# A change to a kernel

A Trainium2 kernel in raw Bass. Each change is traced through the code before it is run; then its result is given, and at the end why.

## The inputs

From the reference program:

~~~python
kernel_name = 'mk_gps_d1_gnn_r8_198a88'
~~~

The reference program's inputs, by name, type and shape:

~~~text
x: float32 [6250, 256]
src: int32 [206250]
dst: int32 [206250]
edge_attr_16: float32 [206250, 16]
L0_gnn_W1: float32 [256, 256]
L0_gnn_b1: float32 [256]
L0_gnn_W2: float32 [256, 256]
L0_gnn_b2: float32 [256]
L0_gnn_eps: float32 [1]
L0_mix_Wq: float32 [256, 256]
L0_mix_Wkv: float32 [512, 256]
L0_mix_Wproj: float32 [256, 256]
L0_mix_bproj: float32 [256]
L0_ffn_W_ih: float32 [1024, 256]
L0_ffn_W_hh: float32 [1024, 256]
L0_ffn_b_ih: float32 [1024]
L0_ffn_b_hh: float32 [1024]
L0_ffn_W_lin: float32 [2, 256]
L0_ffn_b_lin: float32 [2]
L0_ffn_fw_att: float32 [1, 256]
L0_ffn_bw_att: float32 [1, 256]
~~~

## The kernel

This version passes the check below. Parts that the changes do not touch are left out, as marked.

~~~python
from contextlib import ExitStack
import concourse.bass as bass
from concourse import mybir
F32 = mybir.dt.float32
BF16 = mybir.dt.bfloat16
I32 = mybir.dt.int32
ALU = mybir.AluOpType
ACT = mybir.ActivationFunctionType
AX = mybir.AxisListType.X
ds = bass.ds
P = 128
N, D = 6250, 256
E = 206250
TP = 125
NT = N // TP
BN = 250
NB = N // BN
EPS = 1e-5
XCH = 5
XT = NT // XCH
EB = 2048
EJ = EB // P
NS = -(-E // EB)
ETAIL = E - (NS - 1) * EB
WIN = 128
WSHIFT = 7
G4 = 4 * D
LS = 50
CH = N // LS
HC = 2 * CH
TOL2 = float(2.0 ** -16) ** 2
COUNT_FROM_ONE = ("m_mm", "pj_ps", "step_done", "pool_tick", "xt_A", "xt_agg", "pj_act", "h_v", "so_act", "k_v", "q_v",
                  "mix_st", "pass_mm", "pre_st0", "pre_st1", "hh_v")
BIG = 12800
def build(nc, a, out):
    x, src, dst = a["x"], a["src"], a["dst"]
    xn_d = nc.dram_tensor("xn_rows", (N + 1, D), F32).ap()
    mix_d = nc.dram_tensor("x_plus_mix", (NB, P, 2 * BN), F32).ap()
    pre_d = nc.dram_tensor("gates_of_x", (LS, P, 4 * HC), F32).ap()
    win_d = nc.dram_tensor("windows", (NS, 2), I32).ap()
    with ExitStack() as ctx:
        def sb(name, cols, dt=F32, parts=P):
            return ctx.enter_context(nc.sbuf_tensor(name, [parts, cols], dt))
        def sem(name):
            return ctx.enter_context(nc.semaphore(name))
# ... lines 46 to 56 left out
        hs = bufB[:, 0:(LS + 1) * HC].rearrange("p (t c j) -> p t c j", c=2, j=CH)
# ... lines 58 to 68 left out
        wihv, whhv = (w[:, :].rearrange("p (k o) -> p k o", k=2) for w in (wih, whh))
# ... lines 70 to 79 left out
        ones = sb("ones", P)
# ... lines 81 to 99 left out
        tick = sb("tick", 32)
        ctxb = sb("ctxb", 2 * P)[:, :].rearrange("p (a n) -> p a n", a=2)
        ksb = sb("ksb", 2 * P)[:, :].rearrange("p (a n) -> p a n", a=2)
        worst, good, flag = sb("worst", 1), sb("good", 1), sb("flag", 1, I32)
# ... lines 104 to 120 left out
        tg_c = [scr[:, 512 * v:512 * v + 2 * HC].rearrange("p (a n) -> p a n", a=2) for v in (0, 1)]
        s_if = scr[:, 1024:1024 + 2 * HC].rearrange("p (a n) -> p a n", a=2)
        s_o, th = scr[:, 1536:1536 + HC], scr[:, 1536 + HC:1536 + 2 * HC]
        prod = scr[:, 2048:2048 + 2 * HC].rearrange("p (a n) -> p a n", a=2)
        init_c = scr[:, 2560:2560 + HC].rearrange("p (c j) -> p c j", c=2)
        h_low = scr[:, 2816:2816 + HC].bitcast(BF16).rearrange("p (u c j) -> p u c j", u=2, c=2)
        pre_kept = [[w[:, 0:2 * HC].rearrange("p (g n) -> p g n", g=2) for w in pair] for pair in ((wq, wk), (wv, wp))]
        dif = src_buf[:, G4:G4 + 4 * (CH - 1)].bitcast(F32).rearrange("p (a j) -> p a j", a=4)
        lg0, gsel = [scr[:, v * BN:(v + 1) * BN] for v in range(2)], scr[:, 512:512 + BN]
        suf, res = part[2:4], part[4:6]
        outs = [w[0:TP, :].rearrange("p (t d) -> p t d", d=D) for w in (wq, wk)]
        psum = ctx.enter_context(nc.psum_tensor("psum", [P, 8, 512], F32))
        def half(t, m):
            return t[:, :, m * CH:(m + 1) * CH]
        def half_gates(u, m, pair):
            return psum[:, 4 * u + 2 * pair + m, 0:HC].rearrange("p (g j) -> p g j", g=2)
        def fill_to(u, pair):
            return psum[:, 4 * u + 2 * pair:4 * u + 2 * pair + 2, 0:HC].rearrange("p m (g j) -> p m g j", g=2)
        def bank(b, c=2, w=BN, parts=P):
            return psum[0:parts, b, 0:c * w].rearrange("p (c n) -> p c n", c=c)
        S = {n: sem(n) for n in (
            "ld_edges", "ld_w", "ld_w12", "ld_small", "ld_bias", "src_filled", "ident_ok", "const_ok", "const_v",
            "edge_v", "rel_ok", "win_st", "win_ok", "tr_ps", "tr_sb", "ln_v", "ln_std", "ln_r", "std_act", "eps_v", "xn_ok", "xn_st", "filled",
            "bias_v", "bias_mv", "agg_zero",
            "idx_ok", "pool_tick", "gat0", "gat1", "oh_ok", "pass_mm", "agg_v", "step_done",
            "xr_ld0", "xr_ld1", "xt_ps", "xt_agg", "xt_slot", "xt_A", "k_ps", "k_neg", "k_act", "q_neg", "k_v", "m_mm",
            "ctx_sb", "ctx_z", "ctx_ps", "ctx_v",
            "q_ps", "q_act", "q_v", "nd_ps", "nd_v", "pj_ps", "pj_act", "mix_st", "x2_ld0", "x2_ld1",
            "y1_ps", "y1_act", "mx_ld0", "mx_ld1", "y2_ps", "x1_v", "mean_ps", "xc_v", "sq_act", "var_ps", "var_v", "xs_v",
            "st_v", "g_mm", "i_mm", "f_mm", "o_mm", "si_act", "sf_act", "so_act", "prod_v", "c_v", "th_act", "h_v",
            "sw_d", "sw_v", "cnt_mm", "cnt_z", "flag_v", "w_low", "pre_mm", "kept_v", "pre_st0", "pre_st1", "pre_ld0", "pre_ld1",
            "hif_mm", "hgo_mm", "htg_act", "hc_v", "hth_act", "hh_v", "fill_a", "fill_d",
            "pe_swept", "lin_v", "lg_mm", "lg_act", "lg_g", "lg_v", "cum_v", "suf_act", "t_v", "out_mm", "out_act", "out_st0", "out_st1")}
        ld_x = [sem(f"ld_x{q}") for q in range(XCH)]
        groups = []
        for g in range(EJ // 4):
            groups.append(([dst_f[:, (4 * g + j) * P:(4 * g + j + 1) * P] for j in range(4)], NS,
                           relT[:, 4 * g:4 * g + 4, :], "edge"))
# ... lines 159 to 169 left out
        def gnn_schedule(e, step):
            with e.Fori(0, NT // 2) as i:
                for u in range(2):
                    step(2 * i + u, u, "tile", 2 * i + u)
            step(None, None, "context", None)
            with e.Fori(0, (NB - 1) // 2) as i:
                for v in range(2):
                    step(NT + 4 * i + 2 * v, 0, "block", 2 * i + v, v)
                    step(NT + 4 * i + 2 * v + 1, 1, None, None)
            step(NT + 2 * NB - 2, 0, "block", NB - 1, 0)
            for s in range(NT + 2 * NB - 1, NS):
                step(s, s % 2, None, None)
        GATE_ORDER = (2, 0, 1, 3)
        HALF_ORDER = (0, 1, 2, 3)
        def skewed(e, iteration, stages):
            first = stages + 1
            for i in range(first):
                iteration(i, i % 2)
            pairs = (NB - first) // 2
            with e.Fori(0, pairs) as r:
                for u in range(2):
                    iteration(first + 2 * r + u, (first + u) % 2, inner=True)
            for i in range(first + 2 * pairs, NB + stages - 1):
                iteration(i, i % 2)
# ... lines 194 to 222 left out
            def step(s, u, what, b, v=0):
                if what == "tile":
                    sp.wait_ge(S["m_mm"], 1 + b)
                    sp.dma_start(xr_s[u], xn_d[ds(b * TP, TP), :]).then_inc(S[f"xr_ld{u}"], 16)
                if what == "block":
                    sp.wait_ge(S["pj_ps"], 1 + b)
                    sp.dma_start(x2[v],
                                 x[ds(b * BN, BN), :].rearrange("(t p) d -> p t d", p=TP)).then_inc(S[f"x2_ld{v}"], 16)
                    sp.wait_ge(S["pj_act"], 1 + b + 1)
                    sp.dma_start(mix_d[ds(b, 1), :, :].rearrange("b p n -> p (b n)"),
                                 mixo[:, :]).then_inc(S["mix_st"], 16)
# ... lines 234 to 238 left out
            def tail(i, par, inner=False):
                if inner or i < NB:
                    if inner or i >= 2:
                        sp.wait_ge(S["x1_v"], 2 * (i - 1))
                    sp.dma_start(mixi[par], mix_d[ds(i, 1), :, :].rearrange("b p (c n) -> p (b c) n", c=2)).then_inc(S[f"mx_ld{par}"], 16)
# ... lines 244 to 254 left out
            def store(i, par):
                sp.wait_ge(S["out_act"], i + 1)
                sp.dma_start(out[ds(i * BN, BN), :].rearrange("(t p) d -> p t d", p=TP), outs[par]).then_inc(S[f"out_st{par}"], 16)
# ... lines 258 to 294 left out
            def step(s, u, what, b, v=0):
                if what == "context":
                    return
                first = isinstance(s, int) and s < 2
                if not first:
                    pool.wait_ge(S["step_done"], 1 + s)
                pool.wait_ge(S["pool_tick"], 1 + s)
                pool.tensor_copy(idx[:, u, :], srcT[:, :, ds(s, 1)].rearrange("p j s -> p (j s)")).then_inc(S["idx_ok"], 1)
                pool.wait_ge(S["idx_ok"], s + 1)
                pool.tensor_tensor(tick[0:1, 0:1], ones[0:1, 0:1], ones[0:1, 0:1], ALU.add
                                   ).then_inc(S["pool_tick"], 1)
                for j in range(EJ):
                    pool.indirect_dma_start(out=gath[:, u, j, :], out_offset=None, in_=xn_d,
                                            in_offset=bass.IndirectOffsetOnAxis(ap=idx[:, u, j:j + 1], axis=0)
                                            ).then_inc(S[f"gat{u}"], 16)
# ... lines 310 to 314 left out
        def _(pe):
# ... lines 316 to 440 left out
            def gate_bank(u, m):
                return psum[:, 4 * u + m // 2, (m % 2) * CH:(m % 2 + 1) * CH]
            def project(t, u):
                for g in GATE_ORDER:
                    mm(psum[:, 4 * u + g, 0:HC], bias24[:, :], sel24[:, g * HC:(g + 1) * HC],
                       start=True, stop=False, skip_group_check=True)
                    for m in (2 * g, 2 * g + 1):
                        for c in range(2):
                            last = mm(gate_bank(u, m), wihv[:, c, m * P:(m + 1) * P],
                                      ls_in[:, ds(t, 1), c, :].rearrange("p t j -> p (t j)"),
                                      start=False, stop=False, skip_group_check=True)
                    last.then_inc(S["pre_mm"], 1)
            def recur(weights, h, u, gates, done):
                for m in gates:
                    for c in range(2):
                        last = mm(gate_bank(u, m), weights[c][:, m * P:(m + 1) * P], h[c],
                                  start=False, stop=(c == 1), skip_group_check=True)
                last.then_inc(done, 1)
            def first_step(t, u):
                h = [h_low[:, u, c, :] for c in range(2)]
                pe.wait_ge(S["h_v"], 1 + t)
                pe.wait_ge(S["kept_v"], 4 * t + 1)
                recur(whb, h, u, (4, 5), S["g_mm"])
                pe.wait_ge(S["kept_v"], 4 * t + 2)
                recur(whb, h, u, (0, 1), S["i_mm"])
                pe.wait_ge(S["kept_v"], 4 * t + 3)
                recur(whb, h, u, (2, 3), S["f_mm"])
                pe.wait_ge(S["kept_v"], 4 * t + 4)
                recur(whb, h, u, (6, 7), S["o_mm"])
                pe.wait_ge(S["so_act"], 1 + t)
# ... lines 471 to 474 left out
                    first_step(2 * i + u, u)
                    project(2 * i + u + 1, 1 - u)
            first_step(LS - 2, 0)
            project(LS - 1, 1)
            first_step(LS - 1, 1)
            pe.wait_ge(S["st_v"], 7)
            def half_mm(u, m, gate, k, h):
                slot = {0: (1, 0), 1: (1, 1), 2: (0, 0), 3: (0, 1)}[gate]
                return mm(half_gates(u, m, slot[0])[:, slot[1], :], whhv[:, k, (2 * gate + m) * P:(2 * gate + m + 1) * P], h,
                          start=False, stop=(k == 1), skip_group_check=True)
            def time_step(done, t, u):
                h = [hs[:, ds(t, 1), c, :].rearrange("p t j -> p (t j)") for c in range(2)]
                pe.wait_ge(S["fill_a"], done + 1)
                pe.wait_ge(S["fill_d"], done + 1)
                pe.wait_ge(S["hh_v"], 2 * done + 1)
                for g in HALF_ORDER:
                    half_mm(u, 0, g, 0, h[0])
                for g in HALF_ORDER[0:2]:
                    half_mm(u, 1, g, 0, h[0])
                pe.wait_ge(S["hh_v"], 2 * done + 2)
                half_mm(u, 0, 0, 1, h[1])
                half_mm(u, 0, 1, 1, h[1]).then_inc(S["hif_mm"], 1)
                half_mm(u, 0, 2, 1, h[1])
                half_mm(u, 0, 3, 1, h[1]).then_inc(S["hgo_mm"], 1)
                for g in HALF_ORDER[2:4]:
                    half_mm(u, 1, g, 0, h[0])
                half_mm(u, 1, 0, 1, h[1])
                half_mm(u, 1, 1, 1, h[1]).then_inc(S["hif_mm"], 1)
                half_mm(u, 1, 2, 1, h[1])
                half_mm(u, 1, 3, 1, h[1]).then_inc(S["hgo_mm"], 1)
            k_r_, go = pe.alloc_register("pe_sweeps"), pe.alloc_register("pe_go")
            pe.reg_mov(k_r_, 0)
            pe.reg_mov(go, CH)
            with pe.While(lambda: pe.snap(go) > pe.snap(k_r_)):
                kv = pe.snap(k_r_)
                base = pe.snap(kv * LS)
                with pe.Fori(0, LS // 2) as i:
                    for u in range(2):
                        time_step(pe.snap(base + 2 * i + u), 2 * i + u, u)
                pe.wait_ge(S["sw_v"], kv + 1)
                pe.wait_ge(S["cnt_z"], kv + 1)
                mm(psum[0:1, 6, 400:401], good[:, :], ones[:, 0:1], start=False, stop=True,
                   skip_group_check=True).then_inc(S["cnt_mm"], 1)
                pe.wait_ge(S["flag_v"], kv + 1)
                pe.reg_add(k_r_, kv, 1)
                pe.reg_mov(go, pe.value_load(flag[0:1, 0:1], min_val=0, max_val=CH))
            mm(psum[0:1, 5, 0:1], ones[:, 0:1], ones[:, 0:1], start=True, stop=True).then_inc(S["pe_swept"], 1)
            pe.wait_ge(S["lin_v"], 1)
            def logits(i, par, first):
                if not first:
                    pe.wait_ge(S["lg_g"], i - 1)
                for l in range(2):
                    for k in range(2):
                        last = mm(psum[:, 6 + par, l * BN:(l + 1) * BN], lin_rep[:, 2 * l + k, :],
                                  hs[:, ds(2 * i + 1, 2), k, :], start=(k == 0), stop=(k == 1))
                last.then_inc(S["lg_mm"], 1)
# ... lines 531 to 536 left out
            def rows(i, par, first):
                pe.wait_ge(S["t_v"], 4 * i + 4)
                if not first:
                    pe.wait_ge(S["out_act"], i - 1)
                for t in range(2):
                    for c in range(2):
                        last = pe.transpose(psum[0:TP, par, t * D + c * P:t * D + (c + 1) * P],
                                            res[par][:, c, t * TP:(t + 1) * TP], ident[:, :])
                last.then_inc(S["out_mm"], 1)
# ... lines 546 to 552 left out
        def _(act):
            fn = act.activation
            act.wait_ge(S["eps_v"], 1)
            for n, (blocks, rows, to, kind) in enumerate(groups):
# ... lines 557 to 561 left out
                act.wait_ge(S["tr_ps"], n + 1)
                fn(to, psum[:, 4 + n % 4, :].rearrange("p (j n) -> p j n", j=4)[:, :, 0:rows], ACT.Copy).then_inc(S["tr_sb"], 1)
            act.wait_ge(S["ld_small"], 128)
            def elu_parts(e, r, z, negated, done, b):
                fn(e, z, ACT.Relu, scale=-1.0).then_inc(S[negated], 1)
                fn(r, z, ACT.Relu)
                act.wait_ge(S[negated], b + 1)
                fn(e, e, ACT.Exp, scale=-1.0).then_inc(S[done], 1)
            def step(s, u, what, b, v=0):
                if what == "tile":
                    act.wait_ge(S["xt_ps"], b + 1)
                    act.wait_ge(S["xt_agg"], 1 + b)
                    fn(xt_s[u], bank(2 + u, 2, TP), ACT.Copy).then_inc(S["xt_slot"], 1)
                    act.wait_ge(S["xt_slot"], b + 1)
                    fn(xnT[:, :, ds(b * TP, TP)], xt_s[u], ACT.Copy).then_inc(S["xt_A"], 1)
                    act.wait_ge(S["k_ps"], b + 1)
                    act.wait_ge(S["k_v"], 1 + b)
                    elu_parts(k_e, k_r, psum[0:TP, 4 + u, 0:D], "k_neg", "k_act", b)
                if what == "block":
                    act.wait_ge(S["q_ps"], b + 1)
                    act.wait_ge(S["q_v"], 1 + b)
                    elu_parts(part[0], part[1], bank(2), "q_neg", "q_act", b)
                    act.wait_ge(S["pj_ps"], 1 + b + 1)
                    act.wait_ge(S["mix_st"], 1 + b * 16)
                    for m in range(2):
                        last = fn(mixo[:, m * BN:(m + 1) * BN], bank(5)[:, m, :], ACT.Identity, bias=bpc[:, m:m + 1])
                    last.then_inc(S["pj_act"], 1)
            gnn_schedule(act, step)
            def tail(i, par, inner=False):
                ok = lambda s: inner or 0 <= i - s < NB
                if ok(0):
# ... lines 593 to 595 left out
                    for m in range(2):
                        fn(y1[par][:, m, :], bank(par)[:, m, :], ACT.Relu, bias=b1c[:, m:m + 1]).then_inc(S["y1_act"], 1)
                if ok(2):
                    b, q = i - 2, par
                    act.wait_ge(S["xc_v"], b + 1)
                    if inner or b >= 2:
                        act.wait_ge(S["var_ps"], b - 1)
                    fn(sq[q], xc[q], ACT.Square).then_inc(S["sq_act"], 1)
                if ok(3):
                    b, q = i - 3, 1 - par
                    act.wait_ge(S["var_ps"], b + 1)
                    if inner or b >= 2:
                        act.wait_ge(S["var_v"], b - 1)
                    fn(sd[q], psum[:, 6 + q, 0:BN], ACT.Sqrt, bias=eps_ln[:, :]).then_inc(S["std_act"], 1)
            skewed(act, tail, 4)
            act.wait_ge(S["st_v"], 4)
            def time_step(now, u):
                act.wait_ge(S["g_mm"], now)
                fn(tg_c[u][:, 0, :], psum[:, 4 * u + 2, 0:HC], ACT.Tanh)
                act.wait_ge(S["i_mm"], now)
                fn(s_if[:, 0, :], psum[:, 4 * u, 0:HC], ACT.Sigmoid).then_inc(S["si_act"], 1)
                act.wait_ge(S["f_mm"], now)
                fn(s_if[:, 1, :], psum[:, 4 * u + 1, 0:HC], ACT.Sigmoid).then_inc(S["sf_act"], 1)
                act.wait_ge(S["o_mm"], now)
                fn(s_o[:, :], psum[:, 4 * u + 3, 0:HC], ACT.Sigmoid).then_inc(S["so_act"], 1)
                act.wait_ge(S["c_v"], now)
                fn(th[:, :], tg_c[1 - u][:, 1, :], ACT.Tanh).then_inc(S["th_act"], 1)
            with act.Fori(0, LS // 2) as i:
                for u in range(2):
                    time_step(act.snap(2 * i + u + 1), u)
            for v in range(2):
                act.wait_ge(S[f"pre_st{v}"], 1 + 16 * (LS // 2 - 1))
            act.wait_ge(S["kept_v"], 4 * LS)
            def fill(u, gates):
                fn(fill_to(u, 0), gates[1].rearrange("p g (m j) -> p m g j", m=2), ACT.Copy).then_inc(S["fill_a"], 1)
            def half_gates_out(done, u, m):
                n = 2 * done + m + 1
                act.wait_ge(S["hif_mm"], n)
                fn(half(s_if, m), half_gates(u, m, 1), ACT.Sigmoid)
                act.wait_ge(S["hgo_mm"], n)
                fn(tg_c[u][:, 0, m * CH:(m + 1) * CH], half_gates(u, m, 0)[:, 0, :], ACT.Tanh).then_inc(S["htg_act"], 1)
                fn(s_o[:, m * CH:(m + 1) * CH], half_gates(u, m, 0)[:, 1, :], ACT.Sigmoid)
            def half_cell(done, u, m):
                act.wait_ge(S["hc_v"], 2 * done + m + 1)
                fn(th[:, m * CH:(m + 1) * CH], tg_c[1 - u][:, 1, m * CH:(m + 1) * CH], ACT.Tanh).then_inc(S["hth_act"], 1)
            def sweep_step(done, u):
                for m in range(2):
                    half_gates_out(done, u, m)
                    half_cell(done, u, m)
            def fetch(done, t, u):
                act.wait_ge(S["fill_a"], done + 1)
                act.wait_ge(S["fill_d"], done + 1)
                act.dma_start(pre_in[u].rearrange("p g n -> p (g n)"),
                              pre_d[ds(t + 2, 1), :, :].rearrange("t p n -> (t p) n")).then_inc(S[f"pre_ld{u}"], 16)
            kept = [[w[:, :, :] for w in pre_kept[v]] for v in range(2)]
# ... lines 651 to 655 left out
            with act.While(lambda: act.snap(go) > act.snap(k_r_)):
# ... lines 657 to 662 left out
                with act.Fori(0, LS // 2 - 2) as i:
                    for u in (1, 0):
                        t = 2 * i + 2 - u
                        done = act.snap(base + t)
                        fetch(done, t, u)
                        act.wait_ge(S[f"pre_ld{1 - u}"], 16 * (before + i) + 16)
                        act.wait_ge(S["hth_act"], 2 * done)
                        fill(1 - u, loaded[1 - u])
                        sweep_step(done, u)
                done = act.snap(base + LS - 3)
                fetch(done, LS - 3, 1)
                act.wait_ge(S["pre_ld0"], 16 * before + 16 * (LS // 2 - 1))
                act.wait_ge(S["hth_act"], 2 * done)
                fill(0, loaded[0])
                sweep_step(done, 1)
                done = act.snap(base + LS - 2)
                act.wait_ge(S["pre_ld1"], 16 * before + 16 * (LS // 2 - 1))
                act.wait_ge(S["hth_act"], 2 * done)
                fill(1, loaded[1])
                sweep_step(done, 0)
                done = act.snap(base + LS - 1)
                act.wait_ge(S["hth_act"], 2 * done)
                fill(0, kept[0])
                sweep_step(done, 1)
                act.wait_ge(S["flag_v"], kv + 1)
                act.reg_add(k_r_, kv, 1)
                act.reg_mov(go, act.value_load(flag[0:1, 0:1], min_val=0, max_val=CH))
            def logits(i, par, first):
                act.wait_ge(S["lg_mm"], i + 1)
                if not first:
                    act.wait_ge(S["lg_g"], i - 1)
                fn(lg0[par], psum[:, 6 + par, 0:BN], ACT.Identity, bias=blc[:, 0:1]).then_inc(S["lg_act"], 1)
            logits(0, 0, True)
            logits(1, 1, True)
# ... lines 697 to 701 left out
            def suffix(i, par):
                if not isinstance(i, int) or i >= 2:
                    act.wait_ge(S["t_v"], 4 * i - 4)
                for c in range(2):
                    last = fn(suf[par][:, c, :], cum[:, c, ds(i * BN + 1, BN)], ACT.Identity, bias=tbw[:, c:c + 1],
                              scale=nbw[:, c:c + 1])
                last.then_inc(S["suf_act"], 1)
            def rows_out(i, par):
                act.wait_ge(S["out_mm"], i + 1)
                if not isinstance(i, int) or i >= 2:
                    act.wait_ge(S[f"out_st{par}"], 8 * (i - par))
                fn(outs[par], psum[0:TP, par, :].rearrange("p (t d) -> p t d", t=2), ACT.Copy).then_inc(S["out_act"], 1)
            suffix(0, 0)
            for i in (1, 2):
# ... lines 716 to 721 left out
            rows_out(NB - 1, (NB - 1) % 2)
        @block.vector
        def _(dve):
            tt, ts, stt = dve.tensor_tensor, dve.tensor_scalar, dve.scalar_tensor_tensor
            dve.memset(eps_ln[:, :], EPS).then_inc(S["eps_v"], 1)
            for c, n in enumerate(COUNT_FROM_ONE, 8):
                dve.memset(tick[0:1, c:c + 1], 0.0).then_inc(S[n], 2 if n == "hh_v" else 1)
            dve.memset(src_i[96:NS, :], N).then_inc(S["src_filled"], 1)
            dve.memset(ident[:, :], 0.0).then_inc(S["filled"], 1)
            dve.memset(sel24[0:8, :], 0.0).then_inc(S["filled"], 1)
            dve.memset(ones[:, :], 1.0)
            dve.memset(zrow, 0.0).then_inc(S["filled"], 1)
            dve.wait_ge(S["ld_edges"], 80)
# ... lines 735 to 739 left out
            dve.tensor_copy(win_i[0:NS, 0:1], mn[0:NS, :]).then_inc(S["edge_v"], 1)
            tt(win_i[0:NS, 2:3], mx[0:NS, :], mn[0:NS, :], ALU.subtract).then_inc(S["edge_v"], 1)
            dve.wait_ge(S["edge_v"], 4)
            ts(win_i[0:NS, 3:4], win_i[0:NS, 2:3], WSHIFT, None, ALU.arith_shift_right).then_inc(S["edge_v"], 1)
            ts(dst_f, dst_f, mn[0:NS, 0:1], None, ALU.subtract).then_inc(S["rel_ok"], 1)
            dve.wait_ge(S["edge_v"], 5)
            ts(win_i[0:NS, 1:2], win_i[0:NS, 3:4], 1.0, None, ALU.add).then_inc(S["edge_v"], 1)
            dve.tensor_copy(src_f, src_i).then_inc(S["rel_ok"], 1)
            def row_stats(q):
                dve.wait_ge(ld_x[q], 16)
                for t in range(XT):
                    last = dve.bn_stats(stats[0:TP, 6 * t:6 * t + 6], x_rows[:, q * XT + t, :])
                last.then_inc(S["ln_v"], 1)
                dve.wait_ge(S["ln_v"], 2 * q + 1)
                for t in range(XT):
                    last = dve.bn_aggr(mv[q % 2][0:TP, 2 * t:2 * t + 2], stats[0:TP, 6 * t:6 * t + 6])
                last.then_inc(S["ln_v"], 1)
                dve.wait_ge(S["ln_v"], 2 * q + 2)
            def row_norm(q):
                dve.wait_ge(S["ln_std"], q + 1)
                dve.reciprocal(rstd[q % 2][0:TP, :], rstd[q % 2][0:TP, :]).then_inc(S["ln_r"], 1)
                dve.wait_ge(S["ln_r"], q + 1)
                for t in range(XT):
                    last = ts(x_rows[:, q * XT + t, :], x_rows[:, q * XT + t, :], mv[q % 2][0:TP, 2 * t:2 * t + 1],
                              rstd[q % 2][0:TP, t:t + 1], ALU.subtract, ALU.mult)
                last.then_inc(S["xn_ok"], 1)
                dve.wait_ge(S["xn_ok"], q + 1)
# ... lines 767 to 798 left out
            def step(s, u, what, b, v=0):
                if what == "context":
                    dve.wait_ge(S["m_mm"], 1 + NT)
                    dve.tensor_copy(MT[:, :], psum[:, 6, :]).then_inc(S["ctx_sb"], 1)
                    dve.tensor_copy(ksum[:, :], psum[:, 7, 0:D]).then_inc(S["ctx_sb"], 1)
                    dve.memset(ctxb[:, :, :], 0.0).then_inc(S["ctx_z"], 1)
                    dve.memset(ksb[:, :, :], 0.0).then_inc(S["ctx_z"], 1)
                    dve.wait_ge(S["ctx_z"], 2)
                    dve.wait_ge(S["ctx_ps"], 1)
                    for h in range(2):
                        for g in range(4):
                            q = slice(32 * g, 32 * g + 32)
                            dve.tensor_copy(ctxb[q, h, q], psum[q, 2, h * P + 32 * g:h * P + 32 * g + 32])
                            last = dve.tensor_copy(ksb[q, h, q], psum[q, 3, h * P + 32 * g:h * P + 32 * g + 32])
                    last.then_inc(S["ctx_v"], 1)
                    return
                base = dve.value_load(win_row[0:1, ds(s * 2, 1)], min_val=0, max_val=N - 1)
                n = dve.value_load(win_row[0:1, ds(s * 2 + 1, 1)], min_val=1, max_val=NT)
                p0 = dve.snap(passes)
                with dve.Fori(0, n) as k:
                    dve.wait_ge(S["pass_mm"], 1 + p0 + k)
                    stt(onehot, relT[:, :, ds(s, 1)].broadcast_to([P, EJ, WIN]), pass_off[:, ds(k, 1)],
                        iota_f[:, :].unsqueeze(1).broadcast_to([P, EJ, WIN]), ALU.subtract, ALU.is_equal).then_inc(S["oh_ok"], 1)
                    dve.wait_ge(S["pass_mm"], 1 + p0 + k + 1)
                    at = nc.s_assert_within(base + k * WIN, 0, N - 1,
                                            skip_runtime_bounds_check_because="it is at most the largest of dst")
                    w = agg[:, :, ds(at, WIN)]
                    tt(w, psum[:, 0, 0:2 * WIN].rearrange("p (c w) -> p c w", c=2), w, ALU.add).then_inc(S["agg_v"], 1)
                    dve.wait_ge(S["agg_v"], p0 + k + 1)
                dve.reg_add(passes, p0, n)
                dve.wait_ge(S["step_done"], 1 + s + 1)
                dve.memset(tick[0:1, 2:3], 0.0).then_inc(S["step_done"], 1)
                if what == "tile":
                    dve.wait_ge(S["xt_slot"], b + 1)
                    w = agg[:, :, ds(b * TP, TP)]
                    stt(w, xt_s[u], eps1, w, ALU.mult, ALU.add).then_inc(S["xt_agg"], 1)
                    dve.wait_ge(S["k_act"], b + 1)
                    tt(k_s[u], k_e, k_r, ALU.add).then_inc(S["k_v"], 1)
                    dve.wait_ge(S["xt_agg"], 1 + b + 2)
                if what == "block":
                    dve.wait_ge(S["q_act"], b + 1)
                    dve.wait_ge(S["mix_st"], 1 + b * 16)
                    tt(part[2], part[0], part[1], ALU.add).then_inc(S["q_v"], 1)
                    dve.wait_ge(S["nd_ps"], b + 1)
                    ts(rec, bank(4), 1e-6, None, ALU.max).then_inc(S["nd_v"], 1)
                    dve.wait_ge(S["nd_v"], 3 * b + 1)
                    dve.reciprocal(rec, rec).then_inc(S["nd_v"], 1)
                    dve.wait_ge(S["nd_v"], 3 * b + 2)
                    tt(part[3], bank(3), rec, ALU.mult).then_inc(S["nd_v"], 1)
# ... lines 848 to 880 left out
            dve.wait_ge(S["y1_ps"], NB)
            dve.memset(hs[:, 0, :, :], 0.0).then_inc(S["st_v"], 1)
            dve.wait_ge(S["xs_v"], NB)
            dve.wait_ge(S["var_ps"], NB)
            dve.wait_ge(S["var_ps"], NB)
            dve.memset(init_c[:, :, :], 0.0).then_inc(S["st_v"], 1)
            dve.memset(tg_c[0][:, 1, :], 0.0).then_inc(S["st_v"], 1)
            dve.memset(h_low[:, 0, :, :], 0.0).then_inc(S["st_v"], 1)
            dve.wait_ge(S["st_v"], 4)
            def time_step(now, u, h, gate_o, tanh_c):
                dve.wait_ge(S["si_act"], now)
                tt(prod[:, 0, :], s_if[:, 0, :], tg_c[u][:, 0, :], ALU.mult)
                dve.wait_ge(S["sf_act"], now)
                tt(prod[:, 1, :], s_if[:, 1, :], tg_c[u][:, 1, :], ALU.mult).then_inc(S["prod_v"], 1)
                dve.wait_ge(S["prod_v"], now)
                tt(tg_c[1 - u][:, 1, :], prod[:, 0, :], prod[:, 1, :], ALU.add).then_inc(S["c_v"], 1)
                dve.wait_ge(S["th_act"], now)
                tt(h, gate_o, tanh_c, ALU.mult).then_inc(S["h_v"], 1)
            def keep(t, u, to):
                for j, g in enumerate(GATE_ORDER):
                    dve.wait_ge(S["pre_mm"], 4 * t + j + 1)
                    dve.tensor_copy(to[g], psum[:, 4 * u + g, 0:HC]).then_inc(S["kept_v"], 1)
            def first_step(t, u):
                time_step(t + 1, u, h_low[:, 1 - u, :, :].rearrange("p c j -> p (c j)"), s_o[:, :], th[:, :])
# ... lines 905 to 914 left out
            with dve.Fori(2, LS // 2) as i:
                for v in range(2):
                    dve.wait_ge(S[f"pre_st{v}"], 1 + 16 * (i - 1))
                    keep(2 * i + v, v, to_store[v])
                    first_step(2 * i + v, v)
            dve.wait_ge(S["h_v"], 1 + LS)
            cN = tg_c[0][:, 1, :].rearrange("p (c j) -> p c j", c=2)
            dve.tensor_copy(init_c[:, :, 1:CH], cN[:, :, 0:CH - 1]).then_inc(S["st_v"], 1)
            dve.tensor_copy(hs[:, 0, :, 1:CH], h_low[:, 0, :, 0:CH - 1]).then_inc(S["st_v"], 1)
            dve.wait_ge(S["st_v"], 6)
            dve.tensor_copy(cN, init_c[:, :, :]).then_inc(S["st_v"], 1)
            dve.wait_ge(S["st_v"], 7)
            for v in range(2):
                dve.wait_ge(S[f"pre_st{v}"], 1 + 16 * (LS // 2 - 1))
            def fill(u, gates):
                dve.tensor_copy(fill_to(u, 1), gates[0].rearrange("p g (m j) -> p m g j", m=2)).then_inc(S["fill_d"], 1)
            def half_step(done, t, u, m):
                n = 2 * done + m + 1
                cut = slice(m * CH, (m + 1) * CH)
                dve.wait_ge(S["htg_act"], n)
                tt(half(prod, m), half(s_if, m), half(tg_c[u], m), ALU.mult).then_inc(S["prod_v"], 1)
                dve.wait_ge(S["prod_v"], LS + n)
                tt(tg_c[1 - u][:, 1, cut], prod[:, 0, cut], prod[:, 1, cut], ALU.add).then_inc(S["hc_v"], 1)
                dve.wait_ge(S["hth_act"], n)
                tt(hs[:, ds(t + 1, 1), m, :].rearrange("p t j -> p (t j)"), s_o[:, cut], th[:, cut], ALU.mult).then_inc(S["hh_v"], 1)
            def sweep_step(done, t, u):
                half_step(done, t, u, 0)
                half_step(done, t, u, 1)
            kept = [[w[:, :, :] for w in pre_kept[v]] for v in range(2)]
            loaded = [[pre_in[v][:, 0:2, :], pre_in[v][:, 2:4, :]] for v in range(2)]
            fill(0, kept[0])
            dve.memset(psum[0:1, 6, 400:401], 0.0).then_inc(S["cnt_z"], 1)
            k_r_, go = dve.alloc_register("dve_sweeps"), dve.alloc_register("dve_go")
            dve.reg_mov(k_r_, 0)
            dve.reg_mov(go, CH)
            with dve.While(lambda: dve.snap(go) > dve.snap(k_r_)):
                kv = dve.snap(k_r_)
                base = dve.snap(kv * LS)
# ... lines 953 to 957 left out
                        t = 2 * i + 2 - u
                        dve.wait_ge(S[f"pre_ld{1 - u}"], 16 * (before + i) + 16)
                        fill(1 - u, loaded[1 - u])
                        sweep_step(dve.snap(base + t), t, u)
                fill(0, kept[0])
                sweep_step(dve.snap(base + LS - 1), LS - 1, 1)
                dve.wait_ge(S["hh_v"], 2 * base + (2 + 2 * LS))
                cN = tg_c[0][:, 1, :].rearrange("p (c j) -> p c j", c=2)
                tt(dif[:, 0:2, :], hs[:, LS, :, 0:CH - 1], hs[:, 0, :, 1:CH], ALU.subtract)
                tt(dif[:, 2:4, :], cN[:, :, 0:CH - 1], init_c[:, :, 1:CH], ALU.subtract).then_inc(S["sw_d"], 1)
                dve.wait_ge(S["sw_d"], kv * 6 + 1)
                tt(dif[:, :, :], dif[:, :, :], dif[:, :, :], ALU.mult).then_inc(S["sw_d"], 1)
                dve.tensor_copy(init_c[:, :, 1:CH], cN[:, :, 0:CH - 1]).then_inc(S["sw_d"], 1)
                dve.tensor_copy(hs[:, 0, :, 1:CH], hs[:, LS, :, 0:CH - 1]).then_inc(S["sw_d"], 1)
                dve.wait_ge(S["sw_d"], kv * 6 + 4)
                dve.tensor_reduce(worst[:, :], dif[:, :, :].rearrange("p a j -> p (a j)"), AX, ALU.max).then_inc(S["sw_d"], 1)
                dve.tensor_copy(cN, init_c[:, :, :]).then_inc(S["sw_d"], 1)
                dve.wait_ge(S["sw_d"], kv * 6 + 6)
                ts(good[:, :], worst[:, :], TOL2, None, ALU.is_le).then_inc(S["sw_v"], 1)
                dve.wait_ge(S["cnt_mm"], kv + 1)
                ts(flag[0:1, :], psum[0:1, 6, 400:401], P - 0.5, float(CH), ALU.is_lt, ALU.mult).then_inc(S["flag_v"], 1)
                dve.wait_ge(S["flag_v"], kv + 1)
                dve.memset(psum[0:1, 6, 400:401], 0.0).then_inc(S["cnt_z"], 1)
                dve.reg_add(k_r_, kv, 1)
                dve.reg_mov(go, dve.value_load(flag[0:1, 0:1], min_val=0, max_val=CH))
            dve.wait_ge(S["pe_swept"], 1)
            dve.tensor_copy(lin_rep, lin_c[:, :].unsqueeze(2).broadcast_to([P, 4, P])).then_inc(S["lin_v"], 1)
            dve.memset(cum[:, :, 0:1], 0.0).then_inc(S["cum_v"], 1)
            def gate(i, par, first):
                dve.wait_ge(S["lg_act"], i + 1)
                stt(gsel[:, :], psum[:, 6 + par, BN:2 * BN], blc[:, 1:2], lg0[par], ALU.add, ALU.is_gt).then_inc(S["lg_g"], 1)
                dve.wait_ge(S["lg_g"], i + 1)
                for c in range(2):
                    last = tt(cum[:, c, 1:N + 1].rearrange("p (j t) -> p t j", t=LS)[:, ds(2 * i, 2), :],
                              hs[:, ds(2 * i + 1, 2), c, :], gsel[:, :].rearrange("p (t j) -> p t j", t=2), ALU.mult)
                last.then_inc(S["lg_v"], 1)
                dve.wait_ge(S["lg_v"], i + 1)
# ... lines 995 to 998 left out
            for c in range(2):
                dve.tensor_tensor_scan(cum[:, c, 1:N + 1], ones[:, 0:1].broadcast_to([P, N]), cum[:, c, 1:N + 1], 0.0,
                                       ALU.mult, ALU.add).then_inc(S["cum_v"], 1)
            dve.wait_ge(S["cum_v"], 3)
            for c in range(2):
                ts(tbw[:, c:c + 1], cum[:, c, N:N + 1], bwc[:, c:c + 1], None, ALU.mult).then_inc(S["cum_v"], 1)
            def results(i, par, first):
                if not first:
# ... lines 1007 to 1013 left out
                for c in range(2):
                    stt(res[par][:, c, :], cum[:, c, ds(i * BN, BN)], fwc[:, c:c + 1], res[par][:, c, :],
                        ALU.mult, ALU.add).then_inc(S["t_v"], 1)
                dve.wait_ge(S["t_v"], 4 * i + 3)
                dve.wait_ge(S["suf_act"], i + 1)
                tt(res[par], res[par], suf[par], ALU.add).then_inc(S["t_v"], 1)
            results(0, 0, True)
            results(1, 1, True)
# ... lines 1022 to 1025 left out
_INS = ["x", "src", "dst", "L0_gnn_W1", "L0_gnn_b1", "L0_gnn_W2", "L0_gnn_b2", "L0_gnn_eps",
        "L0_mix_Wq", "L0_mix_Wkv", "L0_mix_Wproj", "L0_mix_bproj", "L0_ffn_W_ih", "L0_ffn_W_hh", "L0_ffn_b_ih",
        "L0_ffn_b_hh", "L0_ffn_W_lin", "L0_ffn_b_lin", "L0_ffn_fw_att", "L0_ffn_bw_att"]
def kernel(**inputs):
# ... lines 1030 to 1035 left out
    for name in _INS:
        v = _np.ascontiguousarray(inputs[name])
        arrays[f"in_{name}_dram"] = v
        aps[name] = nc.dram_tensor(f"in_{name}_dram", v.shape, _mybir.dt.from_np(v.dtype), kind="ExternalInput").ap()
    out = nc.dram_tensor("out_0_dram", (N, D), _mybir.dt.float32, kind="ExternalOutput").ap()
# ... lines 1041 to 1044 left out
~~~

## The check

Each version is built for the chip and then run in the instruction-level simulator with its race detector on. The run must end, and the outputs must be finite and agree with the reference within bounds. A version can fail by a data race, a semaphore race, a deadlock, NaN or inf, wrong values, a read of memory that it has not written, or a refusal by the build. The simulator fills memory that was never written with NaN and refuses most reads of bytes that still belong to an earlier tile.

## Change 1, to the kernel above

~~~diff
--- before.py
+++ after.py
@@ -30,7 +30,7 @@
 HC = 2 * CH
 TOL2 = float(2.0 ** -16) ** 2
 COUNT_FROM_ONE = ("m_mm", "pj_ps", "step_done", "pool_tick", "xt_A", "xt_agg", "pj_act", "h_v", "so_act", "k_v", "q_v",
-                  "mix_st", "pass_mm", "pre_st0", "pre_st1", "hh_v")
+                  "mix_st", "pass_mm", "pre_st0", "pre_st1")
 BIG = 12800
 def build(nc, a, out):
     x, src, dst = a["x"], a["src"], a["dst"]
@@ -130,12 +130,8 @@
         suf, res = part[2:4], part[4:6]
         outs = [w[0:TP, :].rearrange("p (t d) -> p t d", d=D) for w in (wq, wk)]
         psum = ctx.enter_context(nc.psum_tensor("psum", [P, 8, 512], F32))
-        def half(t, m):
-            return t[:, :, m * CH:(m + 1) * CH]
-        def half_gates(u, m, pair):
-            return psum[:, 4 * u + 2 * pair + m, 0:HC].rearrange("p (g j) -> p g j", g=2)
         def fill_to(u, pair):
-            return psum[:, 4 * u + 2 * pair:4 * u + 2 * pair + 2, 0:HC].rearrange("p m (g j) -> p m g j", g=2)
+            return psum[:, 4 * u + 2 - 2 * pair:4 * u + 4 - 2 * pair, 0:HC]
         def bank(b, c=2, w=BN, parts=P):
             return psum[0:parts, b, 0:c * w].rearrange("p (c n) -> p c n", c=c)
         S = {n: sem(n) for n in (
@@ -149,7 +145,7 @@
             "y1_ps", "y1_act", "mx_ld0", "mx_ld1", "y2_ps", "x1_v", "mean_ps", "xc_v", "sq_act", "var_ps", "var_v", "xs_v",
             "st_v", "g_mm", "i_mm", "f_mm", "o_mm", "si_act", "sf_act", "so_act", "prod_v", "c_v", "th_act", "h_v",
             "sw_d", "sw_v", "cnt_mm", "cnt_z", "flag_v", "w_low", "pre_mm", "kept_v", "pre_st0", "pre_st1", "pre_ld0", "pre_ld1",
-            "hif_mm", "hgo_mm", "htg_act", "hc_v", "hth_act", "hh_v", "fill_a", "fill_d",
+            "fill_a", "fill_d",
             "pe_swept", "lin_v", "lg_mm", "lg_act", "lg_g", "lg_v", "cum_v", "suf_act", "t_v", "out_mm", "out_act", "out_st0", "out_st1")}
         ld_x = [sem(f"ld_x{q}") for q in range(XCH)]
         groups = []
@@ -180,7 +176,6 @@
             for s in range(NT + 2 * NB - 1, NS):
                 step(s, s % 2, None, None)
         GATE_ORDER = (2, 0, 1, 3)
-        HALF_ORDER = (0, 1, 2, 3)
         def skewed(e, iteration, stages):
             first = stages + 1
             for i in range(first):
@@ -478,42 +473,28 @@
             project(LS - 1, 1)
             first_step(LS - 1, 1)
             pe.wait_ge(S["st_v"], 7)
-            def half_mm(u, m, gate, k, h):
-                slot = {0: (1, 0), 1: (1, 1), 2: (0, 0), 3: (0, 1)}[gate]
-                return mm(half_gates(u, m, slot[0])[:, slot[1], :], whhv[:, k, (2 * gate + m) * P:(2 * gate + m + 1) * P], h,
-                          start=False, stop=(k == 1), skip_group_check=True)
             def time_step(done, t, u):
                 h = [hs[:, ds(t, 1), c, :].rearrange("p t j -> p (t j)") for c in range(2)]
-                pe.wait_ge(S["fill_a"], done + 1)
-                pe.wait_ge(S["fill_d"], done + 1)
-                pe.wait_ge(S["hh_v"], 2 * done + 1)
-                for g in HALF_ORDER:
-                    half_mm(u, 0, g, 0, h[0])
-                for g in HALF_ORDER[0:2]:
-                    half_mm(u, 1, g, 0, h[0])
-                pe.wait_ge(S["hh_v"], 2 * done + 2)
-                half_mm(u, 0, 0, 1, h[1])
-                half_mm(u, 0, 1, 1, h[1]).then_inc(S["hif_mm"], 1)
-                half_mm(u, 0, 2, 1, h[1])
-                half_mm(u, 0, 3, 1, h[1]).then_inc(S["hgo_mm"], 1)
-                for g in HALF_ORDER[2:4]:
-                    half_mm(u, 1, g, 0, h[0])
-                half_mm(u, 1, 0, 1, h[1])
-                half_mm(u, 1, 1, 1, h[1]).then_inc(S["hif_mm"], 1)
-                half_mm(u, 1, 2, 1, h[1])
-                half_mm(u, 1, 3, 1, h[1]).then_inc(S["hgo_mm"], 1)
+                weights = [whhv[:, c, :] for c in range(2)]
+                pe.wait_ge(S["fill_a"], done - (LS - 1))
+                pe.wait_ge(S["fill_d"], done - (LS - 1))
+                pe.wait_ge(S["h_v"], 1 + done)
+                recur(weights, h, u, (4, 5), S["g_mm"])
+                recur(weights, h, u, (0, 1), S["i_mm"])
+                recur(weights, h, u, (2, 3), S["f_mm"])
+                recur(weights, h, u, (6, 7), S["o_mm"])
             k_r_, go = pe.alloc_register("pe_sweeps"), pe.alloc_register("pe_go")
             pe.reg_mov(k_r_, 0)
             pe.reg_mov(go, CH)
             with pe.While(lambda: pe.snap(go) > pe.snap(k_r_)):
                 kv = pe.snap(k_r_)
-                base = pe.snap(kv * LS)
+                base = pe.snap(kv * LS + LS)
                 with pe.Fori(0, LS // 2) as i:
                     for u in range(2):
                         time_step(pe.snap(base + 2 * i + u), 2 * i + u, u)
                 pe.wait_ge(S["sw_v"], kv + 1)
                 pe.wait_ge(S["cnt_z"], kv + 1)
-                mm(psum[0:1, 6, 400:401], good[:, :], ones[:, 0:1], start=False, stop=True,
+                mm(psum[0:1, 4, 400:401], good[:, :], ones[:, 0:1], start=False, stop=True,
                    skip_group_check=True).then_inc(S["cnt_mm"], 1)
                 pe.wait_ge(S["flag_v"], kv + 1)
                 pe.reg_add(k_r_, kv, 1)
@@ -627,21 +608,9 @@
                 act.wait_ge(S[f"pre_st{v}"], 1 + 16 * (LS // 2 - 1))
             act.wait_ge(S["kept_v"], 4 * LS)
             def fill(u, gates):
-                fn(fill_to(u, 0), gates[1].rearrange("p g (m j) -> p m g j", m=2), ACT.Copy).then_inc(S["fill_a"], 1)
-            def half_gates_out(done, u, m):
-                n = 2 * done + m + 1
-                act.wait_ge(S["hif_mm"], n)
-                fn(half(s_if, m), half_gates(u, m, 1), ACT.Sigmoid)
-                act.wait_ge(S["hgo_mm"], n)
-                fn(tg_c[u][:, 0, m * CH:(m + 1) * CH], half_gates(u, m, 0)[:, 0, :], ACT.Tanh).then_inc(S["htg_act"], 1)
-                fn(s_o[:, m * CH:(m + 1) * CH], half_gates(u, m, 0)[:, 1, :], ACT.Sigmoid)
-            def half_cell(done, u, m):
-                act.wait_ge(S["hc_v"], 2 * done + m + 1)
-                fn(th[:, m * CH:(m + 1) * CH], tg_c[1 - u][:, 1, m * CH:(m + 1) * CH], ACT.Tanh).then_inc(S["hth_act"], 1)
+                fn(fill_to(u, 0), gates[1], ACT.Copy).then_inc(S["fill_a"], 1)
             def sweep_step(done, u):
-                for m in range(2):
-                    half_gates_out(done, u, m)
-                    half_cell(done, u, m)
+                time_step(LS + 1 + done, u)
             def fetch(done, t, u):
                 act.wait_ge(S["fill_a"], done + 1)
                 act.wait_ge(S["fill_d"], done + 1)
@@ -666,22 +635,22 @@
                         done = act.snap(base + t)
                         fetch(done, t, u)
                         act.wait_ge(S[f"pre_ld{1 - u}"], 16 * (before + i) + 16)
-                        act.wait_ge(S["hth_act"], 2 * done)
+                        act.wait_ge(S["th_act"], LS + done)
                         fill(1 - u, loaded[1 - u])
                         sweep_step(done, u)
                 done = act.snap(base + LS - 3)
                 fetch(done, LS - 3, 1)
                 act.wait_ge(S["pre_ld0"], 16 * before + 16 * (LS // 2 - 1))
-                act.wait_ge(S["hth_act"], 2 * done)
+                act.wait_ge(S["th_act"], LS + done)
                 fill(0, loaded[0])
                 sweep_step(done, 1)
                 done = act.snap(base + LS - 2)
                 act.wait_ge(S["pre_ld1"], 16 * before + 16 * (LS // 2 - 1))
-                act.wait_ge(S["hth_act"], 2 * done)
+                act.wait_ge(S["th_act"], LS + done)
                 fill(1, loaded[1])
                 sweep_step(done, 0)
                 done = act.snap(base + LS - 1)
-                act.wait_ge(S["hth_act"], 2 * done)
+                act.wait_ge(S["th_act"], LS + done)
                 fill(0, kept[0])
                 sweep_step(done, 1)
                 act.wait_ge(S["flag_v"], kv + 1)
@@ -725,7 +694,7 @@
             tt, ts, stt = dve.tensor_tensor, dve.tensor_scalar, dve.scalar_tensor_tensor
             dve.memset(eps_ln[:, :], EPS).then_inc(S["eps_v"], 1)
             for c, n in enumerate(COUNT_FROM_ONE, 8):
-                dve.memset(tick[0:1, c:c + 1], 0.0).then_inc(S[n], 2 if n == "hh_v" else 1)
+                dve.memset(tick[0:1, c:c + 1], 0.0).then_inc(S[n], 1)
             dve.memset(src_i[96:NS, :], N).then_inc(S["src_filled"], 1)
             dve.memset(ident[:, :], 0.0).then_inc(S["filled"], 1)
             dve.memset(sel24[0:8, :], 0.0).then_inc(S["filled"], 1)
@@ -927,23 +896,13 @@
             for v in range(2):
                 dve.wait_ge(S[f"pre_st{v}"], 1 + 16 * (LS // 2 - 1))
             def fill(u, gates):
-                dve.tensor_copy(fill_to(u, 1), gates[0].rearrange("p g (m j) -> p m g j", m=2)).then_inc(S["fill_d"], 1)
-            def half_step(done, t, u, m):
-                n = 2 * done + m + 1
-                cut = slice(m * CH, (m + 1) * CH)
-                dve.wait_ge(S["htg_act"], n)
-                tt(half(prod, m), half(s_if, m), half(tg_c[u], m), ALU.mult).then_inc(S["prod_v"], 1)
-                dve.wait_ge(S["prod_v"], LS + n)
-                tt(tg_c[1 - u][:, 1, cut], prod[:, 0, cut], prod[:, 1, cut], ALU.add).then_inc(S["hc_v"], 1)
-                dve.wait_ge(S["hth_act"], n)
-                tt(hs[:, ds(t + 1, 1), m, :].rearrange("p t j -> p (t j)"), s_o[:, cut], th[:, cut], ALU.mult).then_inc(S["hh_v"], 1)
+                dve.tensor_copy(fill_to(u, 1), gates[0]).then_inc(S["fill_d"], 1)
             def sweep_step(done, t, u):
-                half_step(done, t, u, 0)
-                half_step(done, t, u, 1)
+                time_step(LS + 1 + done, u, hs[:, ds(t + 1, 1), :, :].rearrange("p t c j -> p (t c j)"), s_o[:, :], th[:, :])
             kept = [[w[:, :, :] for w in pre_kept[v]] for v in range(2)]
             loaded = [[pre_in[v][:, 0:2, :], pre_in[v][:, 2:4, :]] for v in range(2)]
             fill(0, kept[0])
-            dve.memset(psum[0:1, 6, 400:401], 0.0).then_inc(S["cnt_z"], 1)
+            dve.memset(psum[0:1, 4, 400:401], 0.0).then_inc(S["cnt_z"], 1)
             k_r_, go = dve.alloc_register("dve_sweeps"), dve.alloc_register("dve_go")
             dve.reg_mov(k_r_, 0)
             dve.reg_mov(go, CH)
@@ -961,7 +920,7 @@
                         sweep_step(dve.snap(base + t), t, u)
                 fill(0, kept[0])
                 sweep_step(dve.snap(base + LS - 1), LS - 1, 1)
-                dve.wait_ge(S["hh_v"], 2 * base + (2 + 2 * LS))
+                dve.wait_ge(S["h_v"], 1 + base + 2 * LS)
                 cN = tg_c[0][:, 1, :].rearrange("p (c j) -> p c j", c=2)
                 tt(dif[:, 0:2, :], hs[:, LS, :, 0:CH - 1], hs[:, 0, :, 1:CH], ALU.subtract)
                 tt(dif[:, 2:4, :], cN[:, :, 0:CH - 1], init_c[:, :, 1:CH], ALU.subtract).then_inc(S["sw_d"], 1)
@@ -975,9 +934,9 @@
                 dve.wait_ge(S["sw_d"], kv * 6 + 6)
                 ts(good[:, :], worst[:, :], TOL2, None, ALU.is_le).then_inc(S["sw_v"], 1)
                 dve.wait_ge(S["cnt_mm"], kv + 1)
-                ts(flag[0:1, :], psum[0:1, 6, 400:401], P - 0.5, float(CH), ALU.is_lt, ALU.mult).then_inc(S["flag_v"], 1)
+                ts(flag[0:1, :], psum[0:1, 4, 400:401], P - 0.5, float(CH), ALU.is_lt, ALU.mult).then_inc(S["flag_v"], 1)
                 dve.wait_ge(S["flag_v"], kv + 1)
-                dve.memset(psum[0:1, 6, 400:401], 0.0).then_inc(S["cnt_z"], 1)
+                dve.memset(psum[0:1, 4, 400:401], 0.0).then_inc(S["cnt_z"], 1)
                 dve.reg_add(k_r_, kv, 1)
                 dve.reg_mov(go, dve.value_load(flag[0:1, 0:1], min_val=0, max_val=CH))
             dve.wait_ge(S["pe_swept"], 1)
~~~

### Trace

1. Hunks in order.
   - `COUNT_FROM_ONE` loses `hh_v`.
   - `half` and `half_gates` go. `fill_to(u, pair)` becomes banks 4u+2-2·pair and the next one, columns 0:250.
   - Semaphores `hif_mm, hgo_mm, htg_act, hc_v, hth_act, hh_v` go, and so does `HALF_ORDER`.
   - PE `time_step` now uses `recur` with `whhv`, and its `base` gains LS. The count matmul moves from bank 6 to bank 4, column 400.
   - ACT `fill` copies straight, `sweep_step` calls the first pass's `time_step`, and the `hth_act` waits become `th_act >= LS + done`.
   - The DVE start memset loop always increments by 1. `fill` and `sweep_step` change alike, and the closing wait is on `h_v`.
   - The flag read and both `cnt_z` memsets move to bank 4.

2. Gate layout. `keep` stores `to[g]` from bank 4u+g. The kept pair [0] must hold i,f and [1] must hold g,o, since the old slots placed gates 0,1 in pair 1, filled from `gates[0]`. Now ACT puts `gates[1]` in banks 4u+2, 4u+3 and DVE puts `gates[0]` in 4u, 4u+1. PE's `gate_bank(u, m)` puts gate m//2 in bank 4u+m//2 at column (m%2)·125. ACT's `time_step` reads g from 4u+2, i from 4u, f from 4u+1 and o from 4u+3. All agree. Source [P,2,250] and destination [P,2,250] match. Column n of a gate is (m, j) on both sides, so dropping the rearrange is right.

3. Weights. `weights[c][:, m * P:(m + 1) * P]` over `whhv[:, c, :]` gives, for m = 2·gate+half, the same columns as the old `(2 * gate + m) * P`. The moving operand `h[c]` is hs[t, c], 125 columns. Sum over c = 0, 1 is complete for every m.

4. Do the matmuls without start add onto the fills? The Trainium skill's PSUM page says engine writes leave the has_written bits alone. `project` issued its bias matmul with `start=True` over 0:HC of each bank, setting those bits, and no later start matmul touches the banks before the sweeps end. So `start=False` adds onto the copied gates.

5. Count cell. In bank 4, column 400, the last `start=True` for u=1 cleared the bit. The first count matmul overwrites and later ones add onto the zero of `cnt_z`. Both give the sum of `good`. PE, flag read and both memsets all name bank 4, so no stray bank 6 remains among the printed lines.

6. Semaphore values, first sweep. After the first pass `g_mm, i_mm, f_mm, o_mm, si_act, sf_act, prod_v, c_v, th_act` are 50, and `h_v` is 51.
   - t=0: PE has base 50, done 50. It waits `fill_a >= 1`, `fill_d >= 1`, `h_v >= 51`. ACT and DVE use now = 51, and each count reaches 51 in this step.
   - t=25: PE done 75, fills >= 26, `h_v >= 76`. ACT now = 76.
   - t=49: PE done 99, fills >= 50, `h_v >= 100`. Afterwards `h_v` is 101, and DVE waits 1+0+100 = 101.
   - Second sweep t=0: PE done 100, fills >= 51, supplied by `fill(0, kept[0])` issued before the last step. DVE's closing wait is 1+50+100 = 151, the true count. No offset slips.

7. Can PE start t=0 of sweep 1 on stale hs[0]? `h_v >= 101` is already met, but PE has waited `sw_v` and `flag_v`, and DVE's rewrite of hs[0] is covered by `sw_d >= kv * 6 + 4` before those. For sweep 0, `pe.wait_ge(S["st_v"], 7)` covers it, because step 7 follows DVE's wait for 6.

8. Scratch reuse. ACT at step t writes `tg_c[u][:, 0]`, `s_if`, `s_o` only after `g_mm`, `i_mm`, `o_mm` of t, which PE issued after `h_v` of t-1. DVE had then finished every read of step t-1. `th` is written after `c_v` of t, later still. DVE writes `tg_c[1-u][:, 1]`, last read by ACT's tanh at t-2 and by DVE's own product at t-1, both behind th_act and prod_v waits. DVE reads `s_o` after `th_act`; ACT is strict FIFO and the o sigmoid precedes with its own increment before th.

9. Same-engine DVE reads. The sum of products waits `prod_v >= now`. The first product has the second instruction between it and the sum and is followed by that semaphore, so the stale-read hazard in the Trainium skill's VectorE page does not arise.

10. Fill against earlier readers. At step t ACT fills set 1-u, banks 4(1-u)+2 and +3, last read by its own tanh and o sigmoid at t-1. `th_act >= LS + done`: for t=1 that is 51, just the count after t=0; for t=49, 99. DVE fills banks 4(1-u), +1, read by ACT's i and f sigmoids at t-1. DVE passed `si_act`, `sf_act` and `th_act` of t-1 before. PE's t-1 matmuls are over in both cases, since `o_mm` precedes the o sigmoid and `th`.

11. Bank collisions around the moved count cell. DVE memsets bank 4 after `flag_v`, at which point ACT may begin the next sweep: its fill(1) goes to banks 6, 7 and its set-0 reads to banks 0-3. PE starts u=0 in banks 0-3 and touches bank 4 only after `fill_d` of t=1, an increment DVE issues after the memset. The initial memset follows `h_v >= 51`, so ACT has left bank 4 and PE too. Had the cell stayed in bank 6, ACT's fill would now meet it; the move closes that. At loop exit PE's `pe_swept` matmul uses bank 5, separate from bank 4.

12. During a step PE writes banks 4u+0,1,3 while ACT reads 4u+2, then the next. Each read waits for its own gate's increment, which sits on the last matmul of that bank, and none returns to it.

13. Prefetch. `fetch` still waits both fills >= done+1 with ACT's base kv·50, unchanged. `pre_in[u]` was consumed by then.

14. Operand shapes. `hs[:, ds(t+1,1), :, :]` flattens to 250 contiguous columns, like `s_o` and `th`. All PSUM writes are fp32, within one instruction over two banks as the earlier fill also did; the page on PSUM limits only a matmul to one bank.

15. Left-out lines (ACT 651-655, 657-662, DVE 953-957) hold the first fill and the t=0 step; they are not altered, and whether one names a removed semaphore cannot be seen. The counts above fit one fill and one step there in each loop, besides ACT's first fill before its loop.

16. Forecast: a pass. The riskiest access is the bank 4 count memset beside ACT's next fill. It is closed by ACT's fill target `4 * u + 2 - 2 * pair` giving banks 6, 7, and by PE's wait on `fill_d`. The remaining doubt is in unseen lines.

Verdict before the run: it passes the check (chance of passing: 92 in 100).

### Result

The version passed the check. It also gave the right result on a Trainium2 chip.

## Why change 1 passed

A near version failed with a data race:

~~~text
PsumBankConflict: PSUM bank conflict (core 0): Activation WRITE(psum) and the earlier DVE WRITE(psum) both use PSUM bank 6, partitions 0-31, and nothing orders them: the earlier instruction is DVE instruction #1283 and engine Activation is only synchronized with DVE instructions through #1282.
Prior Instruction I-4286 : DVE Memset out=[dt.float32@psum_set+3472:[[4096, 1], [1, 1]]] mode=Const constant=0  update:S[cnt_z]++1
Current Instruction I-2690 : ACT Activation out=[dt.float32@psum_set+3072:[[4096, 128], [512, 2], [1, 250]]] in=[dt.float32@wp_set:[[512, 128], [1, 500]], 0, 1, 0] func=ActivationFunctionType.Copy  update:S[fill_a]++1
~~~

From that version to this one:

~~~diff
--- before.py
+++ after.py
@@ -495,5 +495,5 @@
                 pe.wait_ge(S["sw_v"], kv + 1)
                 pe.wait_ge(S["cnt_z"], kv + 1)
-                mm(psum[0:1, 6, 400:401], good[:, :], ones[:, 0:1], start=False, stop=True,
+                mm(psum[0:1, 4, 400:401], good[:, :], ones[:, 0:1], start=False, stop=True,
                    skip_group_check=True).then_inc(S["cnt_mm"], 1)
                 pe.wait_ge(S["flag_v"], kv + 1)
@@ -903,5 +903,5 @@
             loaded = [[pre_in[v][:, 0:2, :], pre_in[v][:, 2:4, :]] for v in range(2)]
             fill(0, kept[0])
-            dve.memset(psum[0:1, 6, 400:401], 0.0).then_inc(S["cnt_z"], 1)
+            dve.memset(psum[0:1, 4, 400:401], 0.0).then_inc(S["cnt_z"], 1)
             k_r_, go = dve.alloc_register("dve_sweeps"), dve.alloc_register("dve_go")
             dve.reg_mov(k_r_, 0)
@@ -935,7 +935,7 @@
                 ts(good[:, :], worst[:, :], TOL2, None, ALU.is_le).then_inc(S["sw_v"], 1)
                 dve.wait_ge(S["cnt_mm"], kv + 1)
-                ts(flag[0:1, :], psum[0:1, 6, 400:401], P - 0.5, float(CH), ALU.is_lt, ALU.mult).then_inc(S["flag_v"], 1)
+                ts(flag[0:1, :], psum[0:1, 4, 400:401], P - 0.5, float(CH), ALU.is_lt, ALU.mult).then_inc(S["flag_v"], 1)
                 dve.wait_ge(S["flag_v"], kv + 1)
-                dve.memset(psum[0:1, 6, 400:401], 0.0).then_inc(S["cnt_z"], 1)
+                dve.memset(psum[0:1, 4, 400:401], 0.0).then_inc(S["cnt_z"], 1)
                 dve.reg_add(k_r_, kv, 1)
                 dve.reg_mov(go, dve.value_load(flag[0:1, 0:1], min_val=0, max_val=CH))
~~~

The change swaps which engine fills which banks. `fill_to` now returns `4 * u + 2 - 2 * pair`, so ACT's fill of set 1 writes banks 6 and 7 and DVE's writes banks 4 and 5. Before, DVE owned the fill of bank 6, where the convergence count sat.

The count cell is zeroed by DVE's `memset(...).then_inc(S["cnt_z"], 1)`. In the printed code only PE waits on `cnt_z`. In the near version that memset stayed in bank 6. The message gives its address as 3472, which is 6·512 + 400, and ACT's write as 3072, the start of bank 6, reading `wp_set`. ACT is synchronised through #1282 and the memset is #1283, so nothing orders the two. Columns 0:250 and 400 do not overlap, yet the message reports a conflict by bank and partitions. The PSUM page gives the same rule: guard by bank and quadrant, not by address.

`psum[0:1, 4, 400:401]` puts the cell in a bank that DVE itself fills. DVE's fill of set 1 follows the memset in its own queue. PE reaches bank 4 in a step only after `fill_d`, and ACT reads it only after `i_mm`. The count matmul waits for `cnt_z`, and the flag read for `cnt_mm`. Whether the message caught the memset before the loop or the one inside is not printed; both moved.

The trace in hindsight. The forecast was right. Step 11 decided it: it placed ACT's next `fill(1)` in banks 6 and 7, saw that it "would now meet" a cell left in bank 6, and followed the bank 4 memset to PE through `fill_d`. The near version's message confirms that conflict.



Recounted: `h_v` goes 51, 101, 151; PE's fill waits are 1, 26, 50 and then 51; 50 fills per sweep plus the first one supply them.

Step 13 took ACT's `base`, and step 15 the first fill and the t=0 step, from left-out lines. Step 2 inferred which gates the kept pairs hold. The pass settles for this run that these lines fit and name no removed semaphore.

To carry over. When a change swaps which engine writes which PSUM banks, list every small cell kept in the spare columns of those banks, and check that its memset is ordered with the bank's new writer, by bank and quadrant rather than by column.
